# A change to a kernel

A Trainium2 kernel in Tile for eight cores. Each change is traced through the code before it is run; then its result is given, and at the end why.

## The reference

~~~python
import numpy as np
import jax
import jax.numpy as jnp
def _softmax(x, axis=-1):
    return jax.nn.softmax(x, axis=axis)
def _gelu(x):
    return jax.nn.gelu(x, approximate=True)
def _silu(x):
    return jax.nn.silu(x)
def _sigmoid(x):
    return jax.nn.sigmoid(x)
def _layernorm(x, axis=-1, eps=1e-05):
    m = jnp.mean(x, axis=axis, keepdims=True)
    v = jnp.var(x, axis=axis, keepdims=True)
    return (x - m) / jnp.sqrt(v + eps)
def _scatter_add(tgt, idx, src, axis=0):
    return tgt.at[idx].add(src)
def _segment_sum(src, seg, n):
    return jax.ops.segment_sum(src, seg, n)
kernel_name = 'mk_seq_preln_d1_jaxref_r8_30cbd6'
def setup_float32(seed: int=0):
    np.random.seed(seed)
    _w = jnp.asarray
    def _L0_attn_setup():
        import jax, jax.numpy as jnp
        import numpy as np
        DIM = 128
        B, N = (8, 512)
        EPS = 1e-06
        key = jax.random.key(0)
        k1, k2, k3, k4 = jax.random.split(key, 4)
        x = jax.random.normal(k1, (B, N, DIM), dtype=jnp.float32)
        s = 1.0 / np.sqrt(DIM)
        W_qkv = jax.random.uniform(k2, (3 * DIM, DIM), jnp.float32, -s, s)
        W_out = jax.random.uniform(k3, (DIM, DIM), jnp.float32, -s, s)
        b_out = jax.random.uniform(k4, (DIM,), jnp.float32, -s, s)
        return {'x': x, 'W_qkv': W_qkv, 'W_out': W_out, 'b_out': b_out}
    _L0_attn_in = _L0_attn_setup()
    def _L0_ffn_setup():
        import math
        import jax, jax.numpy as jnp
        from jax import lax
        import numpy as np
        E = 16
        K = 2
        CF = 1.25
        key = jax.random.key(0)
        k0, k1, k2, k3, k4 = jax.random.split(key, 5)
        B, S, D, H = (2, 256, 128, 128)
        scale = 0.02
        return {'x': jax.random.normal(k0, (B, S, D), dtype=jnp.float32), 'router_w': jax.random.normal(k1, (D, E), dtype=jnp.float32) * scale, 'gate_w': jax.random.normal(k2, (E, D, H), dtype=jnp.float32) * scale, 'up_w': jax.random.normal(k3, (E, D, H), dtype=jnp.float32) * scale, 'down_w': jax.random.normal(k4, (E, H, D), dtype=jnp.float32) * scale}
    _L0_ffn_in = _L0_ffn_setup()
    _d = {'L0_attn_x': _L0_attn_in['x'], 'L0_attn_W_qkv': _L0_attn_in['W_qkv'], 'L0_attn_W_out': _L0_attn_in['W_out'], 'L0_attn_b_out': _L0_attn_in['b_out'], 'L0_ffn_router_w': _L0_ffn_in['router_w'], 'L0_ffn_gate_w': _L0_ffn_in['gate_w'], 'L0_ffn_up_w': _L0_ffn_in['up_w'], 'L0_ffn_down_w': _L0_ffn_in['down_w']}
    _x0 = _d['L0_attn_x']
    _d['L0_attn_x'] = jax.random.normal(jax.random.fold_in(jax.random.key(0), 1), (16, 256, 128), dtype=_x0.dtype)
    del _x0
    return _d
def reference_float32(L0_attn_x, L0_attn_W_qkv, L0_attn_W_out, L0_attn_b_out, L0_ffn_router_w, L0_ffn_gate_w, L0_ffn_up_w, L0_ffn_down_w):
    def _L0_attn_ref(x, W_qkv, W_out, b_out):
        import jax, jax.numpy as jnp
        import numpy as np
        DIM = 128
        B, N = (8, 512)
        EPS = 1e-06
        qkv = jnp.einsum('bnd,ed->bne', x, W_qkv)
        q, k, v = jnp.split(qkv, 3, axis=-1)
        q = jax.nn.relu(q) + EPS
        k = jax.nn.relu(k) + EPS
        kv = jnp.einsum('bnd,bne->bde', k, v)
        z = 1.0 / (jnp.einsum('bnd,bd->bn', q, k.sum(axis=1)) + EPS)
        attn = jnp.einsum('bnd,bde,bn->bne', q, kv, z)
        return jnp.einsum('bne,fe->bnf', attn, W_out) + b_out
    def _L0_ffn_ref(x, router_w, gate_w, up_w, down_w):
        import math
        import jax, jax.numpy as jnp
        from jax import lax
        import numpy as np
        E = 16
        K = 2
        CF = 1.25
        B, S, D = x.shape
        xf = x.reshape(-1, D)
        T = B * S
        capacity = max(1, math.ceil(T * K / E * CF))
        Cbuf = K * capacity
        logits = xf @ router_w
        probs = jax.nn.softmax(logits, axis=-1)
        w, idx = lax.top_k(probs, K)
        oh = jax.nn.one_hot(idx, E, dtype=w.dtype)
        rank = jnp.cumsum(oh, axis=0) - oh
        myrank = jnp.sum(rank * oh, axis=-1)
        keep = myrank < capacity
        w = jnp.where(keep, w, 0.0)
        flat_e = idx.reshape(-1)
        flat_w = w.reshape(-1)
        keep_f = keep.reshape(-1)
        tok = jnp.repeat(jnp.arange(T, dtype=jnp.int32), K)
        ohk = jax.nn.one_hot(flat_e, E, dtype=jnp.int32) * keep_f[:, None].astype(jnp.int32)
        pos = jnp.cumsum(ohk, axis=0) - ohk
        slot = jnp.sum(pos * ohk, axis=-1)
        e_idx = jnp.where(keep_f, flat_e, E)
        dispatch = jnp.full((E + 1, Cbuf), T, dtype=jnp.int32).at[e_idx, slot].set(tok)
        wbuf = jnp.zeros((E + 1, Cbuf), dtype=w.dtype).at[e_idx, slot].set(flat_w)
        dispatch = dispatch[:E]
        wbuf = wbuf[:E]
        x_pad = jnp.concatenate([xf, jnp.zeros((1, D), xf.dtype)], axis=0)
        xe = x_pad[dispatch]
        gate = jnp.einsum('ecd,edh->ech', xe, gate_w)
        up = jnp.einsum('ecd,edh->ech', xe, up_w)
        hidden = jax.nn.silu(gate) * up
        out = jnp.einsum('ech,ehd->ecd', hidden, down_w)
        out = out * wbuf[:, :, None]
        combined = jnp.zeros((T + 1, D), dtype=xf.dtype).at[dispatch.reshape(-1)].add(out.reshape(-1, D))
        return combined[:T].reshape(B, S, D)
    x = L0_attn_x
    x = x + _L0_attn_ref(_layernorm(x, axis=-1), L0_attn_W_qkv, L0_attn_W_out, L0_attn_b_out)
    x = x + _L0_ffn_ref(_layernorm(x, axis=-1), L0_ffn_router_w, L0_ffn_gate_w, L0_ffn_up_w, L0_ffn_down_w)
    return x
_drawn_inputs = setup_float32
def setup_float32(seed=0):
    import zlib
    import numpy as np
    out = dict(_drawn_inputs(seed))
    spreads = {}
    factors = {'L0_ffn_router_w': 8.0, 'L0_ffn_gate_w': 8.0, 'L0_ffn_up_w': 8.0, 'L0_ffn_down_w': 8.0}
    for name, (base, spread) in spreads.items():
        noise = np.random.default_rng([zlib.crc32(name.encode()), seed]).standard_normal(out[name].shape)
        drawn = base * np.exp(spread * noise) if base else spread * noise
        out[name] = jnp.asarray(drawn.astype(out[name].dtype))
    for name, factor in factors.items():
        out[name] = (out[name] * factor).astype(out[name].dtype)
    return out
def setup_inputs():
    return {k: jnp.asarray(v).astype(jnp.bfloat16) for k, v in setup_float32(0).items()}
def reference(**inputs):
    out = reference_float32(**{k: v.astype(jnp.float32) for k, v in inputs.items()})
    return jax.tree.map(lambda v: v.astype(jnp.bfloat16), out)
~~~

## The kernel

This version passes the check below.

~~~python
import struct
import concourse.bass as bass
import concourse.tile as tile
from concourse import mybir
from concourse.libnrt import CoreAddress, get_dma_mask_from_physical
from concourse.replica_groups import logical_to_physical_core_id
F32 = mybir.dt.float32
BF16 = mybir.dt.bfloat16
AF = mybir.ActivationFunctionType
OP = mybir.AluOpType
AX = mybir.AxisListType
ET = mybir.EngineType
D = 128
E = 16
CAP = 640.0
EPS_HI = struct.unpack("<f", struct.pack("<I", struct.unpack("<I", struct.pack("<f", 1e-6))[0] & 0xFFFF0000))[0]
ALL = ("core_a", "core_b", "hbm")
def input_shard_spec():
    return {"L0_attn_x": (ALL, None, None)}
def kernel(tc: tile.TileContext, ins: dict, outs: list) -> None:
    nc = tc.nc
    x_d = ins["L0_attn_x"]
    wqkv_d = ins["L0_attn_W_qkv"]
    wout_d = ins["L0_attn_W_out"]
    bout_d = ins["L0_attn_b_out"]
    rw_d = ins["L0_ffn_router_w"]
    gw_d = ins["L0_ffn_gate_w"]
    uw_d = ins["L0_ffn_up_w"]
    dw_d = ins["L0_ffn_down_w"]
    out = outs[0]
    V, S, G, T = nc.vector, nc.scalar, nc.gpsimd, nc.tensor
    with (
        tc.sbuf_pool(name="const", bufs=1) as cp,
        tc.sbuf_pool(name="work", bufs=1) as wp,
        tc.sbuf_pool(name="moe", bufs=3) as mp,
        tc.psum_pool(name="psR", bufs=1) as pr_,
        tc.manual_schedule(engines={ET.PE, ET.Activation, ET.DVE, ET.Pool, ET.SP}),
    ):
        x_sb = wp.tile([128, 2, 2, D], BF16, name="x_sb")
        nc.sync.dma_start(
            out=x_sb[:].rearrange("p b j d -> p b (j d)"),
            in_=x_d[:, :, :].rearrange("b (p j) d -> p b (j d)", j=2),
        )
        wout = cp.tile([128, D], BF16, name="wout")
        S.dma_start(out=wout[:], in_=wout_d[:, :])
        wqkv = cp.tile([128, 3, D], BF16, name="wqkv")
        nc.sync.dma_start(out=wqkv[:], in_=wqkv_d[:, :].rearrange("(c e) d -> e c d", c=3))
        bout = cp.tile([128, D], BF16, name="bout")
        nc.sync.dma_start(out=bout[:], in_=bout_d[:].partition_broadcast(128))
        rw = cp.tile([128, E], BF16, name="rw")
        nc.sync.dma_start(out=rw[:], in_=rw_d[:, :])
        gw = cp.tile([128, E, D], BF16, name="gw")
        uw = cp.tile([128, E, D], BF16, name="uw")
        dw = cp.tile([128, E, D], BF16, name="dw")
        for h in range(2):
            s = slice(8 * h, 8 * h + 8)
            nc.sync.dma_start(out=gw[:, s, :], in_=gw_d[s, :, :].rearrange("e d h -> d e h"))
            nc.sync.dma_start(out=uw[:, s, :], in_=uw_d[s, :, :].rearrange("e d h -> d e h"))
        nc.sync.dma_start(out=dw[:], in_=dw_d[:, :, :].rearrange("e d h -> d e h"))
        S.preload_act_table(AF.Sqrt)
        idb = cp.tile([128, 128], BF16, name="idb")
        eps1 = cp.tile([128, 1], F32, name="eps1")
        ones = cp.tile([128, 128], BF16, name="ones")
        mean_w = cp.tile([128, 128], BF16, name="mean_w")
        tri = cp.tile([128, 2, 128], BF16, name="tri")
        sel = cp.tile([8, 8], F32, name="sel")
        vo = wp.tile([128, 4, 130], BF16, name="vo")
        V.memset(eps1[:], 1e-5)
        onef = cp.tile([1, 128], F32, name="onef")
        V.memset(onef[:], 1.0)
        eps6 = cp.tile([1, 2], BF16, name="eps6")
        V.memset(eps6[:, 0:1], EPS_HI)
        V.memset(eps6[:, 1:2], 1e-6 - EPS_HI)
        V.memset(ones[:], 1.0)
        V.memset(tri[:], 1.0)
        V.memset(mean_w[:], 1.0 / D)
        V.memset(sel[:], 1.0)
        V.memset(vo[:, :, 128:129], 1.0)
        G.affine_select(
            out=idb[:], in_=ones[:], pattern=[[1, 128]], base=0, channel_multiplier=-1,
            compare_op=OP.is_equal, fill=0.0,
        )
        x4 = x_sb[:].rearrange("p b j d -> p (b j) d")
        pa_cm = tc.psum_pool(name="psA", bufs=1)
        pa = pa_cm.__enter__()
        def bank(tag, shape, dt, name):
            return pa.tile(shape, dt, name=name, tag=tag)
        warm = pa.tile([128, 128], F32, name="warm", tag="W")
        def spin(n):
            for _ in range(n):
                T.matmul(warm[:], lhsT=ones[:], rhs=ones[:], start=True, stop=True)
        spin(24)
        def ln_sqrt(mv, rs, b):
            S.activation(out=rs[:, 2 * b:2 * b + 2, :], in_=mv[:, :, 1:2], func=AF.Sqrt, bias=eps1[:])
        def ln_apply(mv, rs, src, dst, b):
            V.reciprocal(out=rs[:, 2 * b:2 * b + 2, :], in_=rs[:, 2 * b:2 * b + 2, :])
            for j in range(2):
                t = 2 * b + j
                V.tensor_scalar(
                    out=dst[:, t, :], in0=src[:, t, :], scalar1=mv[:, j, 0:1], scalar2=rs[:, t, :],
                    op0=OP.subtract, op1=OP.mult,
                )
        B2 = range(2)
        rs1 = wp.tile([128, 4, 1], F32, name="rs1")
        xn = wp.tile([128, 4, D], BF16, name="xn")
        xnT = wp.tile([128, 4, 128], BF16, name="xnT")
        k_sb = wp.tile([128, 4, 128], BF16, name="k_sb")
        qT = wp.tile([128, 512], BF16, name="qT")
        kvw = wp.tile([128, 2, 130], BF16, name="kvw")
        wT_ps = pr_.tile([128, 3, 128], BF16, name="wT_ps", tag="rA")
        wT = cp.tile([128, 4, 128], BF16, name="wT")
        wvo_ps = pa.tile([128, 128], F32, name="wvo_ps", tag="V0")
        def bn(src, st, b):
            for j in range(2):
                V.bn_stats(out=st[:, j, :], in_=src[:, 2 * b + j, :])
        def aggr(st, mv):
            for j in range(2):
                V.bn_aggr(out=mv[:, j, :], in_=st[:, j, :])
        st1 = [wp.tile([128, 2, 6], F32, name=f"st1{b}") for b in B2]
        mv1 = [wp.tile([128, 2, 2], F32, name=f"mv1{b}") for b in B2]
        bn(x4, st1[0], 0)
        aggr(st1[0], mv1[0])
        bn(x4, st1[1], 1)
        T.transpose(wT_ps[:, 2, :], wout[:], idb[:])
        T.transpose(wT_ps[:, 0, :], wqkv[:, 0, :], idb[:])
        T.transpose(wT_ps[:, 1, :], wqkv[:, 1, :], idb[:])
        spin(4)
        ln_sqrt(mv1[0], rs1, 0)
        S.copy(out=wT[:, 3, :], in_=wT_ps[:, 2, :])
        S.copy(out=wT[:, 0:2, :], in_=wT_ps[:, 0:2, :])
        ln_apply(mv1[0], rs1, x4, xn, 0)
        aggr(st1[1], mv1[1])
        T.matmul(wvo_ps[:], lhsT=wqkv[:, 2, :], rhs=wT[:, 3, :], start=True, stop=True)
        ln_sqrt(mv1[1], rs1, 1)
        ln_apply(mv1[1], rs1, x4, xn, 1)
        idf = cp.tile([128, 128], F32, name="idf")
        G.tensor_copy(out=idf[:], in_=idb[:])
        rwf = cp.tile([128, E], F32, name="rwf")
        G.tensor_copy(out=rwf[:], in_=rw[:])
        xb = wp.tile([128, 4, D], F32, name="xb")
        for b in B2:
            G.tensor_tensor(
                out=xb[:, 2 * b:2 * b + 2, :], in0=x4[:, 2 * b:2 * b + 2, :],
                in1=bout[:].unsqueeze(1).broadcast_to([128, 2, D]), op=OP.add,
            )
        for i in range(2):
            G.affine_select(
                out=tri[:, i, :], in_=tri[:, i, :], pattern=[[1, 128]], base=0, channel_multiplier=-1,
                compare_op=OP.is_gt if i == 0 else OP.is_ge, fill=0.0,
            )
        strict, incl = tri[:, 0, :], tri[:, 1, :]
        pid = nc.sync.partition_id()
        G.affine_select(
            out=sel[:], in_=sel[:], pattern=[[1, 8]], base=0, channel_multiplier=-1, compare_op=OP.is_gt, fill=0.0
        )
        selc = cp.tile([8, 1], F32, name="selc")
        nc.sync.dma_start(out=selc[:], in_=sel[:, bass.ds(pid, 1)])
        pert = cp.tile([1, 4, E], F32, name="pert")
        G.iota(pert[:], pattern=[[0, 4], [1, E]], base=0, channel_multiplier=0, allow_small_or_imprecise_dtypes=True)
        G.tensor_scalar(out=pert[:], in0=pert[:], scalar1=-2.0e-6, scalar2=0.0, op0=OP.mult, op1=OP.add)
        every = [wp.tile([128, 8, 2, D], BF16, name=f"every{b}") for b in B2]
        for b in B2:
            G.memset(every[b][:], 0.0)
        cm_ps = pr_.tile([128, E], F32, name="cm_ps", tag="rA")
        rwc = cp.tile([128, E], F32, name="rwc")
        v_ps, num_ps, xnT_ps = [], [], []
        def xn_transpose(b):
            xnT_ps.append(bank(f"X{b}", [128, 2, 128], BF16, f"xnT_ps{b}"))
            for j in range(2):
                T.transpose(xnT_ps[b][:, j, :], xn[:, 2 * b + j, :], idb[:])
        k_ps, q_ps = [], []
        def keys_values(b):
            k_ps.append(bank(f"V{b}", [128, 2, 128], F32, f"k_ps{b}"))
            v_ps.append(bank(f"X{b}", [128, 2, 128], F32, f"v_ps{b}"))
            for j in range(2):
                T.matmul(k_ps[b][:, j, :], lhsT=xnT[:, 2 * b + j, :], rhs=wT[:, 1, :], start=True, stop=True)
            for j in range(2):
                T.matmul(v_ps[b][:, j, :], lhsT=xnT[:, 2 * b + j, :], rhs=wT[:, 2, :], start=True, stop=True)
            V.tensor_scalar(
                out=k_sb[:, 2 * b:2 * b + 2, :], in0=k_ps[b][:], scalar1=0.0, scalar2=1e-6, op0=OP.max, op1=OP.add
            )
        def queries(b):
            q_ps.append(bank(f"Q{b}", [128, 256], F32, f"q_ps{b}"))
            T.matmul(
                q_ps[b][:], lhsT=wT[:, 0, :], rhs=xnT[:, 2 * b:2 * b + 2, :].rearrange("p t c -> p (t c)"),
                start=True, stop=True,
            )
        def relu_q(b):
            V.tensor_scalar(
                out=qT[:, 256 * b:256 * b + 256], in0=q_ps[b][:], scalar1=0.0, scalar2=1e-6, op0=OP.max, op1=OP.add
            )
        def v_evac(b):
            S.copy(out=vo[:, 2 * b:2 * b + 2, 0:128], in_=v_ps[b][:])
        def key_value(b):
            kvw_ps = bank(f"V{b}", [128, 129], F32, f"kvw_ps{b}")
            for j in range(2):
                T.matmul(kvw_ps[:], lhsT=k_sb[:, 2 * b + j, :], rhs=vo[:, 2 * b + j, 0:129], start=(j == 0), stop=(j == 1))
            S.copy(out=kvw[:, b, 0:129], in_=kvw_ps[:])
        def den_eps(b):
            n = bank(f"Q{b}", [128, 2, 256], F32, f"num_ps{b}")
            num_ps.append(n)
            for j in range(2):
                for i in range(2):
                    T.matmul(
                        n[:, j, 128:129], lhsT=ones[0:1, :], rhs=eps6[:, i:i + 1],
                        start=(i == 0 and j == 0), stop=False, skip_group_check=True,
                    )
        def numerator(b):
            for j in range(2):
                t = 2 * b + j
                T.matmul(
                    num_ps[b][:, j, 0:129], lhsT=qT[:, 128 * t:128 * t + 128], rhs=kvw[:, b, 0:129],
                    start=False, stop=True, skip_group_check=True,
                )
        xn_transpose(0)
        S.copy(out=xnT[:, 0:2, :], in_=xnT_ps[0][:])
        S.copy(out=wT[:, 2, :], in_=wvo_ps[:])
        spin(3)
        T.matmul(cm_ps[:], lhsT=mean_w[:], rhs=rw[:], start=True, stop=True)
        keys_values(0)
        queries(0)
        relu_q(0)
        xn_transpose(1)
        v_evac(0)
        S.copy(out=xnT[:, 2:4, :], in_=xnT_ps[1][:])
        spin(2)
        key_value(0)
        keys_values(1)
        den_eps(0)
        numerator(0)
        queries(1)
        x1 = wp.tile([128, 4, D], F32, name="x1")
        z = wp.tile([128, 4, 1], F32, name="z")
        rs2 = wp.tile([128, 4, 1], F32, name="rs2")
        xn2 = wp.tile([128, 4, D], BF16, name="xn2")
        xTf = wp.tile([128, 4, 128], F32, name="xTf")
        xTb = wp.tile([128, 512], BF16, name="xTb")
        lgc = pr_.tile([128, 6, E], F32, name="lgc", tag="rA")
        lg, cnt_ps = lgc[:, 0:4, :], lgc[0:1, 4:6, :].rearrange("p a e -> p (a e)")
        def recip_den(b):
            s = slice(2 * b, 2 * b + 2)
            V.reciprocal(out=z[:, s, :], in_=num_ps[b][:, :, 128:129])
        def x1_transpose(b):
            ps = bank(f"X{b}", [128, 2, 128], F32, f"x1T{b}")
            for j in range(2):
                T.transpose(ps[:, j, :], x1[:, 2 * b + j, :], idf[:])
            return ps
        def logits(b):
            for t in (2 * b, 2 * b + 1):
                T.matmul(
                    lgc[:, t, :], lhsT=xTf[:, t, :], rhs=rwc[:], start=False, stop=True, skip_group_check=True
                )
        def xn2_transpose(b):
            xT = bank(f"Q{b}", [128, 2, 128], BF16, f"xT{b}")
            for j in range(2):
                T.transpose(xT[:, j, :], xn2[:, 2 * b + j, :], idb[:])
            return xT
        def residual1(t):
            V.scalar_tensor_tensor(
                out=x1[:, t, :], in0=num_ps[t // 2][:, t % 2, 0:128], scalar=z[:, t, :], in1=xb[:, t, :],
                op0=OP.mult, op1=OP.add,
            )
        recip_den(0)
        relu_q(1)
        v_evac(1)
        key_value(1)
        den_eps(1)
        spin(4)
        numerator(1)
        residual1(0)
        residual1(1)
        st2 = [wp.tile([128, 2, 6], F32, name=f"st2{b}") for b in B2]
        mv2 = [wp.tile([128, 2, 2], F32, name=f"mv2{b}") for b in B2]
        bn(x1, st2[0], 0)
        recip_den(1)
        aggr(st2[0], mv2[0])
        V.tensor_tensor(out=rwc[:], in0=rwf[:], in1=cm_ps[:], op=OP.subtract)
        ps0 = x1_transpose(0)
        ln_sqrt(mv2[0], rs2, 0)
        residual1(2)
        V.reciprocal(out=rs2[:, 0:2, :], in_=rs2[:, 0:2, :])
        residual1(3)
        bn(x1, st2[1], 1)
        aggr(st2[1], mv2[1])
        S.copy(out=xTf[:, 0:2, :], in_=ps0[:])
        spin(10)
        T.matmul(
            lg, lhsT=onef[:], rhs=pert[:].rearrange("p t e -> p (t e)"), start=True, stop=False, skip_group_check=True
        )
        ps1 = x1_transpose(1)
        G.tensor_scalar(
            out=xn2[:, 0, :], in0=x1[:, 0, :], scalar1=mv2[0][:, 0, 0:1], scalar2=rs2[:, 0, :],
            op0=OP.subtract, op1=OP.mult,
        )
        S.copy(out=xTf[:, 2:4, :], in_=ps1[:])
        logits(0)
        ln_sqrt(mv2[1], rs2, 1)
        V.tensor_scalar(
            out=xn2[:, 1, :], in0=x1[:, 1, :], scalar1=mv2[0][:, 1, 0:1], scalar2=rs2[:, 1, :],
            op0=OP.subtract, op1=OP.mult,
        )
        xT0 = xn2_transpose(0)
        logits(1)
        S.copy(out=xTb[:, 0:256], in_=xT0[:].rearrange("p t c -> p (t c)"))
        S.preload_act_table_set("silu_and_others")
        spin(4)
        ln_apply(mv2[1], rs2, x1, xn2, 1)
        spin(2)
        xT1 = xn2_transpose(1)
        spin(4)
        m8 = wp.tile([128, 4, 8], F32, name="m8")
        for t in range(4):
            V.max(out=m8[:, t, :], in_=lgc[:, t, :])
        V.tensor_copy(out=xTb[:, 256:512], in_=xT1[:].rearrange("p t c -> p (t c)"))
        pa_cm.__exit__(None, None, None)
        with tc.psum_pool(name="psC", bufs=1, reuse_waits="tile") as pc:
            h_all = wp.tile([128, E, 512], BF16, name="h_all")
            hw = wp.tile([128, 4, E, 128], BF16, name="hw")
            WB = wp.tile([128, 4, E, 128], BF16, name="WB")
            y = wp.tile([128, 4, D], BF16, name="y")
            GP, UP, SG, US = {}, {}, {}, {}
            def gate(e):
                GP[e] = pc.tile([128, 512], F32, name=f"g_ps{e}", tag="g", bufs=3)
                T.matmul(GP[e][:], lhsT=gw[:, e, :], rhs=xTb[:], start=True, stop=True)
            def up(e):
                UP[e] = pc.tile([128, 512], F32, name=f"u_ps{e}", tag="u", bufs=4)
                T.matmul(UP[e][:], lhsT=uw[:, e, :], rhs=xTb[:], start=True, stop=True)
            def silu(e):
                SG[e] = mp.tile([128, 512], BF16, name="sg", bufs=6)
                S.activation(out=SG[e][:], in_=GP[e][:], func=AF.Silu)
            def evac(e):
                US[e] = mp.tile([128, 512], BF16, name="us", bufs=4)
                S.copy(out=US[e][:], in_=UP[e][:])
            def mul(eng, e):
                u = US[e] if e in US else UP[e]
                eng.tensor_tensor(out=h_all[:, e, :], in0=u[:], in1=SG[e][:], op=OP.mult)
            def weigh(eng, t, a, b):
                eng.tensor_tensor(
                    out=hw[:, t, a:b, :], in0=h_all[:, a:b, 128 * t:128 * t + 128], in1=WB[:, t, a:b, :], op=OP.mult
                )
            oh = wp.tile([128, 4, 2, E], BF16, name="oh")
            oht = oh[:].rearrange("p t k e -> p t (k e)")
            dl = wp.tile([128, 4, E + 1], F32, name="dl")
            th = wp.tile([128, 4, E + 1], F32, name="th")
            om = wp.tile([128, 4, E + 1], F32, name="om")
            r = wp.tile([128, 4, E + 1], F32, name="r")
            w2 = wp.tile([128, 4, 1], F32, name="w2")
            zn = wp.tile([128, 4, 1], F32, name="zn")
            zs = wp.tile([128, 4, 1], F32, name="zs")
            xz = wp.tile([128, 2, D], F32, name="xz")
            ohe = wp.tile([128, 4, 2, E], F32, name="ohe")
            wk = wp.tile([128, 4, 2, E], F32, name="wk")
            wm = wp.tile([128, 8, 4, 2], BF16, name="wm")
            wr = wp.tile([8, 8, 128], BF16, name="wr")
            cntf = wp.tile([1, 32], F32, name="cntf")
            allc = wp.tile([8, 32], F32, name="allc")
            V.tensor_tensor(
                out=oh[:], in0=lg.unsqueeze(2).broadcast_to([128, 4, 2, E]),
                in1=m8[:, :, 0:2].unsqueeze(3).broadcast_to([128, 4, 2, E]), op=OP.is_equal,
            )
            V.tensor_tensor(out=dl[:, :, E:E + 1], in0=m8[:, :, 1:2], in1=m8[:, :, 0:1], op=OP.subtract)
            V.tensor_tensor(
                out=dl[:, :, 0:E], in0=lg, in1=m8[:, :, 0:1].broadcast_to([128, 4, E]), op=OP.subtract
            )
            V.tensor_tensor(out=dl[:], in0=dl[:], in1=rs2[:].broadcast_to([128, 4, E + 1]), op=OP.mult)
            gate(0)
            silu(0)
            for t in range(4):
                T.matmul(
                    cnt_ps, lhsT=ones[:, 0:1], rhs=oht[:, t, :], start=False, stop=(t == 3), skip_group_check=True
                )
            V.tensor_copy(out=cntf[:], in_=cnt_ps)
            up(0)
            S.activation(out=th[:], in_=dl[:], func=AF.Tanh, scale=0.5)
            gate(1)
            silu(1)
            up(1), gate(2)
            silu(2)
            with tc.collective(replica_groups=[list(range(8))], shared_outs=[allc[:]], sems=1) as cc:
                (recv,) = cc.sems
                inc = cc.remote_dma_broadcast_einops(allc[:], cntf[:], remote_sem=recv, repeat="R p f -> S (R p) f")
                cc.wait_inc(recv, inc, acquire=[allc[:]])
            G.tensor_scalar(out=om[:], in0=th[:], scalar1=-1.0, scalar2=1.0, op0=OP.mult, op1=OP.add)
            G.tensor_copy(out=ohe[:, :, 0, :], in_=oh[:, :, 0, :])
            mul(V, 0)
            V.reciprocal(out=r[:], in_=om[:])
            G.tensor_scalar(out=w2[:], in0=r[:, :, E:E + 1], scalar1=2.0, scalar2=-1.0, op0=OP.mult, op1=OP.add)
            G.tensor_tensor(out=ohe[:, :, 1, :], in0=oh[:, :, 1, :], in1=w2[:].broadcast_to([128, 4, E]), op=OP.mult)
            mul(V, 1)
            up(2), gate(3)
            silu(3)
            mul(V, 2)
            cum_ps = pr_.tile([128, 2, 2, 32], F32, name="cum_ps", tag="rA")
            ohv = oh[:].rearrange("p (b j) k e -> p b j (k e)", b=2)
            def acc(o, l, rhs, first=False, last=False):
                T.matmul(o, lhsT=l, rhs=rhs, start=first, stop=last, skip_group_check=True)
            acc(cum_ps[:], strict, ohv[:, :, 1:2, :].broadcast_to([128, 2, 2, 32]), first=True)
            acc(cum_ps[:, :, 0, :], strict, ohv[:, :, 0, :])
            acc(cum_ps[:, :, 1, :], incl, ohv[:, :, 0, :])
            for j in range(2):
                acc(cum_ps[:, 1, :, :], ones[:], ohv[:, 0, j:j + 1, :].broadcast_to([128, 2, 32]))
            up(3), gate(4)
            evac(3)
            mul(G, 3)
            silu(4)
            acc(
                cum_ps[:].rearrange("p b j f -> p (b j) f"), selc[:].broadcast_to([8, 128]),
                allc[:].unsqueeze(1).broadcast_to([8, 4, 32]), last=True,
            )
            V.scalar_tensor_tensor(
                out=wk[:].rearrange("p t k e -> p t (k e)"), in0=cum_ps[:].rearrange("p b j f -> p (b j) f"), scalar=CAP,
                in1=ohe[:].rearrange("p t k e -> p t (k e)"), op0=OP.is_lt, op1=OP.mult,
            )
            V.tensor_reduce(out=zn[:], in_=r[:, :, 0:E], axis=AX.X, op=OP.add)
            V.tensor_tensor(
                out=wm[:].rearrange("p l t g -> p t g l"),
                in0=wk[:, :, 0, :].rearrange("p t (g l) -> p t g l", g=2),
                in1=wk[:, :, 1, :].rearrange("p t (g l) -> p t g l", g=2), op=OP.add,
            )
            up(4), gate(5)
            silu(5)
            mul(V, 4)
            up(5)
            evac(5)
            mul(G, 5)
            gate(6)
            silu(6)
            wr_ps = pr_.tile([8, 8, 128], BF16, name="wr_ps", tag="rA")
            for l in range(8):
                T.transpose(wr_ps[:, l, :], wm[:, l, :, :].rearrange("p t g -> p (t g)"), idb[:])
            V.tensor_scalar(out=zn[:], in0=zn[:], scalar1=2.0, scalar2=-16.0, op0=OP.mult, op1=OP.add)
            V.tensor_copy(out=wr[:], in_=wr_ps[:])
            for g in range(2):
                for t in range(4):
                    row = 2 * t + g
                    nc.sync.dma_start(
                        out=WB[:, t, 8 * g:8 * g + 8, :].rearrange("p e c -> p (e c)"),
                        in_=wr[row:row + 1, :, :].rearrange("o l c -> o (l c)").unsqueeze(1).broadcast_to([1, 128, 1024]),
                    )
            up(6), gate(7)
            silu(7)
            mul(V, 6)
            V.reciprocal(out=zs[:], in_=zn[:])
            G.tensor_scalar(out=xz[:, 0, :], in0=x1[:, 0, :], scalar1=zn[:, 0, :], scalar2=None, op0=OP.mult)
            up(7), gate(8)
            evac(7)
            mul(G, 7)
            silu(8)
            up(8), gate(9)
            silu(9)
            mul(V, 8)
            G.tensor_scalar(out=xz[:, 1, :], in0=x1[:, 1, :], scalar1=zn[:, 1, :], scalar2=None, op0=OP.mult)
            up(9), gate(10)
            silu(10)
            mul(V, 9)
            up(10), gate(11)
            silu(11)
            mul(V, 10)
            o_ps = [None] * 4
            def down(t, a, z, last=False):
                for e in range(a, z):
                    T.matmul(
                        o_ps[t][:], lhsT=hw[:, t, e, :], rhs=dw[:, e, :], start=(e == 0 and t > 1), stop=(last and e == z - 1),
                        skip_group_check=True,
                    )
            def finish(t):
                S.mul(y[:, t, :], o_ps[t][:], zs[:, t, :])
            def finish_add(t):
                V.scalar_tensor_tensor(
                    out=y[:, t, :], in0=o_ps[t][:], scalar=zs[:, t, :], in1=x1[:, t, :], op0=OP.mult, op1=OP.add
                )
            def residual_in(t):
                T.matmul(o_ps[t][:], lhsT=idf[:], rhs=xz[:, t, :], start=True, stop=False, skip_group_check=True)
            weigh(G, 0, 0, 4)
            weigh(V, 0, 4, 8)
            up(11), gate(12)
            evac(11)
            mul(G, 11)
            silu(12)
            weigh(V, 1, 0, 8)
            up(12), gate(13)
            silu(13)
            mul(V, 12)
            up(13), gate(14)
            silu(14)
            evac(13)
            o_ps[0] = pr_.tile([128, 128], F32, name="o_ps0", tag="rA")
            residual_in(0)
            up(14), gate(15)
            silu(15)
            mul(G, 13)
            weigh(G, 3, 0, 6)
            weigh(G, 2, 5, 8)
            mul(V, 14)
            up(15)
            for t in (1, 2):
                o_ps[t] = pc.tile([128, 128], F32, name=f"o_ps{t}", tag="g", bufs=3)
            o_ps[3] = pc.tile([128, 128], F32, name="o_ps3", tag="u", bufs=4)
            down(0, 0, 8)
            residual_in(1)
            down(1, 0, 8)
            weigh(V, 0, 8, 12)
            mul(V, 15)
            down(0, 8, 12)
            weigh(V, 2, 0, 5)
            down(2, 0, 5)
            weigh(V, 1, 8, 12)
            down(1, 8, 12)
            weigh(V, 0, 12, 16)
            down(0, 12, 16, True)
            finish(0)
            weigh(V, 1, 12, 16)
            down(1, 12, 16, True)
            finish(1)
            weigh(V, 2, 8, 16)
            down(3, 0, 6)
            weigh(V, 3, 6, 12)
            weigh(V, 3, 12, 16)
            down(2, 8, 16)
            down(2, 5, 8, True)
            finish_add(2)
            down(3, 6, 12)
            down(3, 12, 16, True)
            finish_add(3)
            parts = [(0, 0, 1), (0, 1, 1), (1, 0, 1), (1, 1, 1)]
            with tc.collective(
                replica_groups=[list(range(8))], shared_outs=[ev[:] for ev in every], sems=4
            ) as cc:
                for arm in tc.SwitchCoreId([ET.Pool], n=128):
                    rank = arm.logical % 8
                    phys = [
                        logical_to_physical_core_id(arm.logical - rank + q, arm.node_id_4) for q in range(8)
                    ]
                    masks = [get_dma_mask_from_physical(p, phys[0]) for p in phys]
                    peer = CoreAddress.from_physical(phys[0])
                    for i, (b, j, n) in enumerate(parts):
                        cc.remote_dma(
                            every[b][:, rank, j:j + n, :].rearrange("p j d -> p (j d)"),
                            y[:, 2 * b + j:2 * b + j + n, :].rearrange("p j d -> p (j d)"),
                            remote_sem=cc.sems[i], pid=peer.pnc, routing_id=peer.rid, dma_engine_mask=masks[rank],
                        )
                    if rank == 0:
                        for i, (b, j, n) in enumerate(parts):
                            cc.wait_inc(
                                cc.sems[i], sum(bin(m).count("1") for m in masks),
                                acquire=[every[b][:, :, j:j + n, :]],
                            )
            for b in B2:
                o_v = out[:, :, :].rearrange("(r b) (p j) d -> b p r (j d)", b=2, j=2)[b]
                nc.sync.dma_start(out=o_v, in_=every[b][:].rearrange("p r j d -> p r (j d)"))
~~~

## The check

Each version is built for the chip and then run in the instruction-level simulator with its race detector on. The run must end, and the outputs must be finite and agree with the reference within bounds. A version can fail by a data race, a semaphore race, a deadlock, NaN or inf, wrong values, a read of memory that it has not written, or a refusal by the build. The simulator fills memory that was never written with NaN and refuses most reads of bytes that still belong to an earlier tile. Tile gives a tile its slot at its first write; tiles of one tag take their slots in the order in which the code first writes them, while other ready work may be reordered; a deadlock over slots is found when the kernel is built. The race detector takes semaphore waits and drains, with what follows from them, as order. Queue order serves between TensorE's matmuls and transposes, except in the row-tile case below; on another engine it does not order a compute instruction's write after an earlier compute instruction's read, whatever the distance. It also counts as data races, when nothing orders them, two engines on one PSUM bank and 32-partition quadrant, reads included; two matmuls from different row tiles of one tiling mode into one bank and quadrant; and two Pool instructions in which different Q7 cores both read or both write the same 16 partitions, the cores being counted from each operand's start partition. A wait on an engine's compute instruction covers its earlier compute instructions. Most reads of SBUF or PSUM bytes last written under another tensor's name are refused, padding included.

## Change 1, to the kernel above

~~~diff
--- before.py
+++ after.py
@@ -63,7 +63,7 @@
         ones = cp.tile([128, 128], BF16, name="ones")
         mean_w = cp.tile([128, 128], BF16, name="mean_w")
         tri = cp.tile([128, 2, 128], BF16, name="tri")
-        sel = cp.tile([8, 8], F32, name="sel")
+        sel = cp.tile([8, 8], BF16, name="sel")
         vo = wp.tile([128, 4, 130], BF16, name="vo")
         V.memset(eps1[:], 1e-5)
         onef = cp.tile([1, 128], F32, name="onef")
@@ -153,7 +153,7 @@
         G.affine_select(
             out=sel[:], in_=sel[:], pattern=[[1, 8]], base=0, channel_multiplier=-1, compare_op=OP.is_gt, fill=0.0
         )
-        selc = cp.tile([8, 1], F32, name="selc")
+        selc = cp.tile([8, 1], BF16, name="selc")
         nc.sync.dma_start(out=selc[:], in_=sel[:, bass.ds(pid, 1)])
         pert = cp.tile([1, 4, E], F32, name="pert")
         G.iota(pert[:], pattern=[[0, 4], [1, E]], base=0, channel_multiplier=0, allow_small_or_imprecise_dtypes=True)
@@ -235,8 +235,8 @@
         xn2 = wp.tile([128, 4, D], BF16, name="xn2")
         xTf = wp.tile([128, 4, 128], F32, name="xTf")
         xTb = wp.tile([128, 512], BF16, name="xTb")
-        lgc = pr_.tile([128, 6, E], F32, name="lgc", tag="rA")
-        lg, cnt_ps = lgc[:, 0:4, :], lgc[0:1, 4:6, :].rearrange("p a e -> p (a e)")
+        lgc = pr_.tile([128, 8, E], F32, name="lgc", tag="rA")
+        lg, cnt_ps = lgc[:, 0:4, :], lgc[0:1, 4:8, :].rearrange("p (b k) e -> p b (k e)", b=2)
         def recip_den(b):
             s = slice(2 * b, 2 * b + 2)
             V.reciprocal(out=z[:, s, :], in_=num_ps[b][:, :, 128:129])
@@ -352,8 +352,8 @@
             wk = wp.tile([128, 4, 2, E], F32, name="wk")
             wm = wp.tile([128, 8, 4, 2], BF16, name="wm")
             wr = wp.tile([8, 8, 128], BF16, name="wr")
-            cntf = wp.tile([1, 32], F32, name="cntf")
-            allc = wp.tile([8, 32], F32, name="allc")
+            cntf = wp.tile([1, 2, 32], BF16, name="cntf")
+            allc = wp.tile([8, 2, 32], BF16, name="allc")
             V.tensor_tensor(
                 out=oh[:], in0=lg.unsqueeze(2).broadcast_to([128, 4, 2, E]),
                 in1=m8[:, :, 0:2].unsqueeze(3).broadcast_to([128, 4, 2, E]), op=OP.is_equal,
@@ -365,10 +365,12 @@
             V.tensor_tensor(out=dl[:], in0=dl[:], in1=rs2[:].broadcast_to([128, 4, E + 1]), op=OP.mult)
             gate(0)
             silu(0)
-            for t in range(4):
-                T.matmul(
-                    cnt_ps, lhsT=ones[:, 0:1], rhs=oht[:, t, :], start=False, stop=(t == 3), skip_group_check=True
-                )
+            for b in B2:
+                for j in range(2):
+                    T.matmul(
+                        cnt_ps[:, b, :], lhsT=ones[:, 0:1], rhs=oht[:, 2 * b + j, :], start=False, stop=(j == 1),
+                        skip_group_check=True,
+                    )
             V.tensor_copy(out=cntf[:], in_=cnt_ps)
             up(0)
             S.activation(out=th[:], in_=dl[:], func=AF.Tanh, scale=0.5)
@@ -378,18 +380,19 @@
             silu(2)
             with tc.collective(replica_groups=[list(range(8))], shared_outs=[allc[:]], sems=1) as cc:
                 (recv,) = cc.sems
-                inc = cc.remote_dma_broadcast_einops(allc[:], cntf[:], remote_sem=recv, repeat="R p f -> S (R p) f")
+                inc = cc.remote_dma_broadcast_einops(
+                    allc[:].rearrange("p b f -> p (b f)"), cntf[:].rearrange("p b f -> p (b f)"), remote_sem=recv,
+                    repeat="R p f -> S (R p) f",
+                )
                 cc.wait_inc(recv, inc, acquire=[allc[:]])
             G.tensor_scalar(out=om[:], in0=th[:], scalar1=-1.0, scalar2=1.0, op0=OP.mult, op1=OP.add)
             G.tensor_copy(out=ohe[:, :, 0, :], in_=oh[:, :, 0, :])
             mul(V, 0)
-            V.reciprocal(out=r[:], in_=om[:])
+            V.reciprocal(out=r[:, :, E:E + 1], in_=om[:, :, E:E + 1])
             G.tensor_scalar(out=w2[:], in0=r[:, :, E:E + 1], scalar1=2.0, scalar2=-1.0, op0=OP.mult, op1=OP.add)
             G.tensor_tensor(out=ohe[:, :, 1, :], in0=oh[:, :, 1, :], in1=w2[:].broadcast_to([128, 4, E]), op=OP.mult)
-            mul(V, 1)
-            up(2), gate(3)
+            gate(3)
             silu(3)
-            mul(V, 2)
             cum_ps = pr_.tile([128, 2, 2, 32], F32, name="cum_ps", tag="rA")
             ohv = oh[:].rearrange("p (b j) k e -> p b j (k e)", b=2)
             def acc(o, l, rhs, first=False, last=False):
@@ -399,36 +402,30 @@
             acc(cum_ps[:, :, 1, :], incl, ohv[:, :, 0, :])
             for j in range(2):
                 acc(cum_ps[:, 1, :, :], ones[:], ohv[:, 0, j:j + 1, :].broadcast_to([128, 2, 32]))
+            for b in B2:
+                acc(
+                    cum_ps[:].rearrange("p b j f -> p (b j) f"), selc[:].broadcast_to([8, 128]),
+                    allc[:, b:b + 1, :].broadcast_to([8, 4, 32]), last=(b == 1),
+                )
+            mul(V, 1)
+            V.scalar_tensor_tensor(
+                out=wk[:].rearrange("p t k e -> p t (k e)"), in0=cum_ps[:].rearrange("p b j f -> p (b j) f"), scalar=CAP,
+                in1=ohe[:].rearrange("p t k e -> p t (k e)"), op0=OP.is_lt, op1=OP.mult,
+            )
+            V.tensor_tensor(
+                out=wm[:].rearrange("p l t g -> p t g l"),
+                in0=wk[:, :, 0, :].rearrange("p t (g l) -> p t g l", g=2),
+                in1=wk[:, :, 1, :].rearrange("p t (g l) -> p t g l", g=2), op=OP.add,
+            )
+            up(2)
+            mul(V, 2)
             up(3), gate(4)
             evac(3)
             mul(G, 3)
             silu(4)
-            acc(
-                cum_ps[:].rearrange("p b j f -> p (b j) f"), selc[:].broadcast_to([8, 128]),
-                allc[:].unsqueeze(1).broadcast_to([8, 4, 32]), last=True,
-            )
-            V.scalar_tensor_tensor(
-                out=wk[:].rearrange("p t k e -> p t (k e)"), in0=cum_ps[:].rearrange("p b j f -> p (b j) f"), scalar=CAP,
-                in1=ohe[:].rearrange("p t k e -> p t (k e)"), op0=OP.is_lt, op1=OP.mult,
-            )
-            V.tensor_reduce(out=zn[:], in_=r[:, :, 0:E], axis=AX.X, op=OP.add)
-            V.tensor_tensor(
-                out=wm[:].rearrange("p l t g -> p t g l"),
-                in0=wk[:, :, 0, :].rearrange("p t (g l) -> p t g l", g=2),
-                in1=wk[:, :, 1, :].rearrange("p t (g l) -> p t g l", g=2), op=OP.add,
-            )
-            up(4), gate(5)
-            silu(5)
-            mul(V, 4)
-            up(5)
-            evac(5)
-            mul(G, 5)
-            gate(6)
-            silu(6)
             wr_ps = pr_.tile([8, 8, 128], BF16, name="wr_ps", tag="rA")
             for l in range(8):
                 T.transpose(wr_ps[:, l, :], wm[:, l, :, :].rearrange("p t g -> p (t g)"), idb[:])
-            V.tensor_scalar(out=zn[:], in0=zn[:], scalar1=2.0, scalar2=-16.0, op0=OP.mult, op1=OP.add)
             V.tensor_copy(out=wr[:], in_=wr_ps[:])
             for g in range(2):
                 for t in range(4):
@@ -437,6 +434,17 @@
                         out=WB[:, t, 8 * g:8 * g + 8, :].rearrange("p e c -> p (e c)"),
                         in_=wr[row:row + 1, :, :].rearrange("o l c -> o (l c)").unsqueeze(1).broadcast_to([1, 128, 1024]),
                     )
+            up(4), gate(5)
+            silu(5)
+            mul(V, 4)
+            V.reciprocal(out=r[:, :, 0:E], in_=om[:, :, 0:E])
+            up(5)
+            evac(5)
+            mul(G, 5)
+            V.tensor_reduce(out=zn[:], in_=r[:, :, 0:E], axis=AX.X, op=OP.add)
+            V.tensor_scalar(out=zn[:], in0=zn[:], scalar1=2.0, scalar2=-16.0, op0=OP.mult, op1=OP.add)
+            gate(6)
+            silu(6)
             up(6), gate(7)
             silu(7)
             mul(V, 6)
~~~

### Trace

1. The diff, in order.
- `sel` and `selc` change from F32 to BF16; the `affine_select` on `sel` and the dynamic DMA `sel[:, bass.ds(pid, 1)]` now handle 2-byte elements.
- `lgc` (tag `rA`, one buffer) grows to [128, 8, 16]; `cnt_ps` becomes [1, 2, 32] over columns 64..127.
- `cntf` is [1, 2, 32] BF16 and `allc` is [8, 2, 32] BF16, 128 bytes a row each, as before.
- The count matmuls run per `b`, two tiles each; the broadcast gets rearranged views.
- `V.reciprocal` of `r` is split into column E early and columns 0..15 later.
- `cum_ps` gets two `allc` matmuls, moved before `mul(V, 1)`; `wk`, `wm`, `wr_ps`, `wr` and the `WB` DMAs move up; `up(2)`, `mul(V, 2)`, `up(4)` to `gate(6)` and the `zn` steps move down.

2. Does BF16 lose counts? `cnt_ps[:, b, :]` sums 0/1 entries of `oht[:, 2*b + j, :]` over 128 partitions and j = 0, 1, so an entry is at most 256. BF16 holds every integer up to 256 exactly. A single sum over four tiles could have reached 512, where odd values above 256 would be lost; the split by `b` avoids that. The sum over cores and over both halves happens in fp32 PSUM, with 0/1 `selc`. So the comparison `is_lt` with 640 sees the same integers.

3. Do the wider count columns start clean? The matmul on `lg` with `start=True` uses `onef` [1, 128], so it writes 128 partitions. The Trainium skill's PSUM page says that such a matmul clears the written bits of the whole 2 KiB bank on the quadrants written. Columns 64..127 are then clear.
- b=0, j=0: `start=False`, bits of columns 64..95 clear, overwrite. j=1: accumulate.
- b=1, j=0: columns 96..127 still clear, overwrite. j=1: accumulate.
The `logits` matmuls touch only columns 0..63 and have no first flag, so nothing clears between. `lgc` takes 8*16*4 = 512 bytes, inside one bank.

4. Shapes of the count path. `lgc[0:1, 4:8, :]` is [1, 4, 16]; "p (b k) e -> p b (k e)" with b=2 gives [1, 2, 32]. Each matmul writes [1, 32] from `ones[:, 0:1]` and [128, 32]. `V.tensor_copy` reads [1, 2, 32] fp32 PSUM and writes BF16 in SBUF; the 4-byte write rule concerns PSUM outputs only, so the cast is legal. It accumulates nothing.

5. Could the count matmuls collide with VectorE on the `lgc` bank? `V.max`, `oh` and `dl` all read `lgc` earlier in the code than the counts, and `tensor_copy` reads after them. They are accesses to one tensor, and Tile serialises any same-bank pair of two engines within a tensor, so the widened slice meets the same waits.

6. The exchange. `allc[:].rearrange("p b f -> p (b f)")` is [8, 64] and the source [1, 64], so "R p f -> S (R p) f" gives eight rows of 64. Row p and half b land at `allc[p, b, :]`. The wait is `cc.wait_inc(recv, inc, acquire=[allc[:]])`, with `inc` returned by the same call, so no hand-counted constant can go stale. The acquire covers both halves, and both new matmul reads follow it in the code.

7. `sel` and `selc`. `V.memset(sel[:], 1.0)` writes before `G.affine_select`, which keeps column i where i - p > 0; column `pid` is 1 for ranks below `pid`. `tri` goes through the same instruction in BF16. The DMA starts at pid*2 bytes, a multiple of the element size, with equal dtypes, so no cast on the `sync` queue. Runs of 2 bytes are slow but move correctly.

8. The new `acc` calls. `selc[:].broadcast_to([8, 128])` is a BF16 stationary with column step 0; the Trainium skill's TensorE page gives the fast weight load a column-step range from -1,023 to 1,024, which contains 0. The rhs `allc[:, b:b + 1, :].broadcast_to([8, 4, 32])` matches out [128, 4, 32]. Both operands are BF16. Are these different row tiles from the K=128 matmuls in the bank? Both K=8 matmuls start at partition 0, and so do the K=128 ones; no two lie in different row tiles of one mode. The first `acc` has `first=True` over all 128 columns, so each later one adds.

9. Does the earlier PE wait on the exchange make a cycle? PE now stalls for `allc` after `gate(3)`. Pool sends and waits after `cntf`, which needs only counts issued before. Every core's send precedes its wait and needs nothing from the stalled matmuls. `om`, `w2` and `ohe` follow the Pool wait; `V.reciprocal(out=r[:, :, E:E + 1], ...)` needs `om` and feeds `w2`; `wk` needs `ohe` and `cum_ps`. Each arrow goes forward in the code.

10. Slots under the new order.
- Tag `g`, 3: gate(3) takes gate 0's slot, read by `silu(0)`; gate(4) waits for silu 1, gate(5) for silu 2, gate(6) for silu 3. All are issued earlier.
- Tag `u`, 4: up(0)..up(3) are fresh; up(4) waits for `mul(V, 0)`, up(5) for `mul(V, 1)`, up(6) for `mul(V, 2)`, up(7) for `evac(3)`. All precede.
- `sg`, 6: silu(6) waits for `mul(V, 0)`.
- `rA`: `cum_ps` after the `lgc` readers, whose last is the `cntf` copy; `wr_ps` after `wk`; `o_ps0` after `V.tensor_copy(out=wr[:], ...)`.
No wait points to later code.

11. Moved reads. `mul(V, 1)` reads `UP[1]` and `SG[1]`, and `mul(V, 2)` follows `up(2)`, so the names exist. `w2` reads only `r[:, :, E:E + 1]`, written just before. `tensor_reduce` reads columns 0..15 after their own reciprocal, whose input `om` was fully written. `zn` is scaled before `zs` and before both `xz` uses. The `WB` DMAs read `wr` after its copy; `WB` has no earlier reader, and `weigh` comes later. Same-engine chains such as `wk` to `wm` are dependencies through named tiles, for which Tile emits the semaphores.

12. Forecast. No fault survives. The riskiest new access is the BF16 count sent in `cntf`; the per-`b` matmuls with `stop=(j == 1)` bound it to 256, and `acquire=[allc[:]]` orders its arrival before the early `acc` reads. The remaining doubt is the broadcast helper's treatment of rearranged views, whose body is not printed. The version should pass.

Verdict before the run: it passes the check (chance of passing: 88 in 100).

### Result

The version passed the check.

## Why change 1 passed

A near version gave wrong values:

~~~text
AssertionError: relative error 1.076907e+00 > 2e-2
assert 1.0769065800443334 < 0.02
~~~

From that version to this one:

~~~diff
--- before.py
+++ after.py
@@ -446,16 +446,4 @@
             gate(6)
             silu(6)
-            wr_ps = pr_.tile([8, 8, 128], BF16, name="wr_ps", tag="rA")
-            for l in range(8):
-                T.transpose(wr_ps[:, l, :], wm[:, l, :, :].rearrange("p t g -> p (t g)"), idb[:])
-            V.tensor_scalar(out=zn[:], in0=zn[:], scalar1=2.0, scalar2=-16.0, op0=OP.mult, op1=OP.add)
-            V.tensor_copy(out=wr[:], in_=wr_ps[:])
-            for g in range(2):
-                for t in range(4):
-                    row = 2 * t + g
-                    nc.sync.dma_start(
-                        out=WB[:, t, 8 * g:8 * g + 8, :].rearrange("p e c -> p (e c)"),
-                        in_=wr[row:row + 1, :, :].rearrange("o l c -> o (l c)").unsqueeze(1).broadcast_to([1, 128, 1024]),
-                    )
             up(6), gate(7)
             silu(7)
~~~

The change could most easily have broken at `zn`, whose affine step moves away from the `wr` work. `r` holds 1/(1 - tanh(d/2)), so twice its 16-column sum minus 16 is the softmax sum Z. One `V.tensor_scalar(out=zn[:], in0=zn[:], scalar1=2.0, scalar2=-16.0, ...)` produces it. That step updates in place, so it must run exactly once between `V.tensor_reduce(out=zn[:], ...)` and `V.reciprocal(out=zs[:], in_=zn[:])`. In the passing version it stands once, before `gate(6)`.

The near version kept the whole old block after `silu(6)` as well. Repeating the transposes, the `wr` copy and the `WB` DMAs rewrites the same values, since `wm` has not changed. The repeated `zn` step does not: it gives 2Z - 16. Then `zs` scales the expert sum by 1/(2Z - 16), negative for Z below 8. The x1 part survives, because `xz` is multiplied by the same `zn`, and `finish_add` adds x1 unscaled. The message, `relative error 1.076907e+00 > 2e-2`, fits a wrongly scaled expert term with no ordering fault. The rule is arithmetic from the code.

The other risk, BF16 counts, is held by the split into `cnt_ps[:, b, :]`, which sums two tiles of 128 tokens per half: at most 256 per entry.

The trace in hindsight. The forecast was right. Steps 2 and 11 decided it: counts bounded at 256, and `zn` scaled before `zs` and `xz`. Step 11 tested only the order; it did not count how often the in-place step runs, which is where the near version failed.

Step 9 is false in "`om`, `w2` and `ohe` follow the Pool wait": `cc.wait_inc` is called without `block_collective=True`, so it executes nothing and holds no engine. Later accesses of `allc` on this core wait for the count, here the two `acc` reads. The absence of a cycle still follows.

Step 12 left the broadcast helper's unprinted body open. The pass settles that its rearranged views work in the simulator; no run on a chip is shown.

To carry over. When a block is moved and split, check that each in-place update in it, such as `zn` = 2·`zn` - 16, remains exactly once between its producer and its readers; copies that rewrite the same values may be harmless, but a repeated in-place update that changes the values again, as this one does, is not.
